# A change to a kernel

A Trainium2 kernel in raw Bass. Each change is traced through the code before it is run; then its result is given, and at the end why.

## The inputs

From the reference program:

~~~python
kernel_name = 'mk_macaron_d2_jaxref_r8_3be298'
~~~

The reference program's inputs, by name, type and shape:

~~~text
L0_attn_x: float32 [1, 1024, 256]
L0_attn_Wq: float32 [256, 256]
L0_attn_bq: float32 [256]
L0_attn_Wk: float32 [256, 256]
L0_attn_bk: float32 [256]
L0_attn_Wv: float32 [256, 256]
L0_attn_bv: float32 [256]
L0_attn_Wo: float32 [256, 256]
L0_attn_bo: float32 [256]
L0_ffn_w1: float32 [1024, 256]
L0_ffn_b1: float32 [1024]
L0_ffn_w2: float32 [256, 1024]
L0_ffn_b2: float32 [256]
L1_attn_in_proj_weight: float32 [1024, 256]
L1_attn_conv1d_weight: float32 [512, 4]
L1_attn_x_proj_weight: float32 [160, 512]
L1_attn_dt_proj_weight: float32 [512, 128]
L1_attn_dt_proj_bias: float32 [512]
L1_attn_A_log: float32 [512, 16]
L1_attn_D: float32 [512]
L1_attn_out_proj_weight: float32 [256, 512]
L1_ffn_centroids: float32 [16, 256]
L1_ffn_gate_bias: float32 [16]
L1_ffn_wg_s: float32 [256, 256]
L1_ffn_wu_s: float32 [256, 256]
L1_ffn_wd_s: float32 [256, 256]
L1_ffn_wg: float32 [16, 256, 128]
L1_ffn_wu: float32 [16, 256, 128]
L1_ffn_wd: float32 [16, 128, 256]
~~~

## The kernel

This version passes the check below. Parts that the changes do not touch are left out, as marked.

~~~python
from contextlib import ExitStack
import numpy as np
import concourse.bass as bass
from concourse import mybir
F = mybir.dt.float32
R = mybir.dt.float32r
BF = mybir.dt.bfloat16
U32 = mybir.dt.uint32
ALU = mybir.AluOpType
ACT = mybir.ActivationFunctionType
AX = mybir.AxisListType.X
P = 128
S = 1024
D = 256
NT = S // P
CH = 512
NCH = S // CH
TC = CH // P
# ... lines 19 to 21 left out
DN = 16
NE = 16
# ... lines 24 to 26 left out
CONST = {}
# ... lines 28 to 34 left out
class Line:
# ... lines 36 to 57 left out
    def last(self):
        return (self.sem.name, self.sem, self.n) if self.n else None
class Slots:
    def __init__(self, items):
        self.free = [(i, []) for i in items]
    def get(self):
        return self.free.pop(0)
    def put(self, item, *tokens):
        self.free.append((item, list(tokens)))
class Area:
    def __init__(self, t, n):
        self.t, self.n, self.at = t, n, 0
    def take(self, n):
        a = self.at
        self.at += n
        assert self.at <= self.n, (self.at, self.n)
        return self.t[:, a:a + n]
def build(nc, d):
    ctx = ExitStack()
    with ctx:
# ... lines 78 to 89 left out
        XN = sb("XN", [P, 2, 2, NCH, CH], R)
        HOT = sb("HOT", [P, 32], R)
        TRI = sb("TRI", [P, 2 * P], BF)
        SM = sb("SM", [P, 320], F)
# ... lines 94 to 101 left out
        dve = Line(nc.vector, sem("s_dve"))
# ... lines 103 to 105 left out
        def cst(name):
            a, n = CONST[name]
            return C[:, a:a + n]
        ident = cst("ident")
        identb, maskS, maskT = (BC16[:, i * P:(i + 1) * P] for i in range(3))
        class Chan:
            def __init__(self, name):
                self.sem, self.n = sem(name), 0
            def __call__(self, out, in_, *tokens):
                sp.wait(*tokens)
                self.n += 16
                nc.sync.dma_start(out, in_).then_inc(self.sem, 16)
                return (self.sem.name, self.sem, self.n)
        def everyone():
            return [x.last for x in lines]
        banks = Slots([PS[:, i, :] for i in range(8)])
        def mm(out, lhsT, rhs, start, stop, *tokens, inc=False, skip=False):
            return pe(lambda e: e.matmul(out, lhsT, rhs, start=start, stop=stop, skip_group_check=skip),
                      *tokens, inc=inc)
        def group(out, pairs, *tokens, start=True, stop=True, skip=False):
            t = None
            for i, (a, b) in enumerate(pairs):
                t = mm(out, a, b, start and i == 0, stop and i == len(pairs) - 1,
                       *(tokens if i == 0 else ()), inc=i == len(pairs) - 1, skip=skip)
            return t
        def three(a, b):
            return [(a[0], b[0]), (a[1], b[0]), (a[0], b[1])]
# ... lines 133 to 135 left out
        def split(hi, lo, src, *tokens, on=None):
            on = on or act
            if on is act:
                t1 = act(lambda e: e.activation(hi, src, ACT.Copy), *tokens)
            else:
                t1 = on(lambda e: e.tensor_copy(hi, src), *tokens)
            t2 = dve(lambda e: e.tensor_tensor(lo, src, hi.bitcast(F), ALU.subtract), t1, *tokens)
            return [t1, t2]
# ... lines 144 to 155 left out
        t_hot = dve(lambda e: e.tensor_copy(HOT[:, :], cst("hot")), t_c)
        def quantize():
            fa = Area(FA, NFA)
            out = []
            for i, (name, Q, n) in enumerate((("w1", W1Q, 2), ("w2", W2Q, 8))):
# ... lines 161 to 169 left out
                t1 = dve(lambda e: e.memset(ones1, 1.0))
                t = mm(bk[:, 0:1], ones1, s[:, 0:1], True, True, t, t1, *fr, inc=True)
                t = dve(lambda e: e.tensor_scalar(s[:, 1:2], bk[:, 0:1], 1.0 / (FF * D), 0.7, ALU.mult, ALU.mult), t)
                banks.put(bk, t)
                t = dve(lambda e: e.tensor_scalar(s[:, 2:3], s[:, 1:2], -1.0, None, ALU.mult), t)
                t = dve(lambda e: e.tensor_scalar(tmp, w, s[:, 2:3], None, ALU.is_le), t)
                t = dve(lambda e: e.scalar_tensor_tensor(Qf, w, s[:, 1:2], tmp, ALU.is_ge, ALU.subtract), t)
                out.append(t)
            return out
        t_w1q, t_w2q = quantize()
        b2h = SM[:, 8:8 + 256]
        t_b2h = pool(lambda e: e.tensor_scalar(b2h, cst("b2"), 0.5, None, ALU.mult), t_c)
# ... lines 182 to 184 left out
        def norm(ch, tmps, st, t_in, t_xnfree, pair=False):
            tk = []
            for i in range(TC):
                t = ch * TC + i
                a = dve(lambda e: e.bn_stats(st[:, i * 6:i * 6 + 6], X[:, t, :]), t_in[t], t_xnfree)
                tk.append(dve(lambda e: e.bn_aggr(st[:, 24 + 2 * i:26 + 2 * i], st[:, i * 6:i * 6 + 6]), a))
            mv = st[:, 24:32].rearrange("p (t c) -> p t c", c=2)
            rs = st[:, 32:36]
            a = pool(lambda e: e.tensor_scalar(rs, mv[:, :, 1], EPS, None, ALU.add), tk)
            a = pool(lambda e: e.tensor_tensor(rs, rs, mhalf, ALU.pow), a, t_eps)
            if pair:
                bp, f0 = banks2.get()
                b0, b1, f1 = bp[:, 0, :], bp[:, 1, :], []
            else:
                b0, f0 = banks.get()
                b1, f1 = banks.get()
            for i in range(TC):
                t = ch * TC + i
                tmp, fr = tmps.get()
                n = dve(lambda e: e.tensor_scalar(tmp, X[:, t, :], st[:, 24 + 2 * i:25 + 2 * i], rs[:, i:i + 1],
                                                  ALU.subtract, ALU.mult), a, *fr)
                tr(b0[:, i * P:i * P + P], tmp[:, 0:P], n, t_c, *f0, inc=False)
                p = tr(b1[:, i * P:i * P + P], tmp[:, P:2 * P], *f1)
                tmps.put(tmp, p)
            out = []
            for k, b in ((0, b0), (1, b1)):
                tt = split(XN[:, 0, k, ch, :], XN[:, 1, k, ch, :], b, p, t_xnfree)
                if not pair:
                    banks.put(b, *tt)
                out += tt
            if pair:
                banks2.put(bp, *out)
            return out, n
        def xn(k, ch, a=0, b=CH):
            return (XN[:, 0, k, ch, a:b], XN[:, 1, k, ch, a:b])
        def ffn0(t_in):
            bar = everyone()
            ra, fa = Area(RA, NRA), Area(FA, NFA)
            H = [ra.take(8 * CH).rearrange("p (f n) -> p f n", f=8) for _ in range(2)]
            t_hfree = [None] * 8
            hs = Slots([fa.take(CH) for _ in range(4)])
            tmps = Slots([fa.take(D) for _ in range(4)])
            sts = [fa.take(40) for _ in range(NCH)]
# ... lines 228 to 230 left out
            for ch in range(NCH):
                st = sts[ch]
                t_xn, t_n = norm(ch, tmps, st, t_in, None)
                Hh, Hl = H
                xa = X[:, ch * TC:ch * TC + TC, :]
                t_b = pool(lambda e: e.tensor_tensor(xa, xa, b2h.unsqueeze(1).broadcast_to([P, TC, D]), ALU.add),
# ... lines 237 to 239 left out
                def down(f):
                    for i in range(TC):
                        acc, fr = accs[i]
                        t = group(acc[:, 0:D], [(Hh[:, f, i * P:i * P + P], W2Q[:, f, :]),
# ... lines 244 to 247 left out
                    t_hfree[f] = t
                for f in range(8):
                    bk, fr = banks.get()
                    ps = [(W1Q[:, k, f * P:f * P + P], x) for k in range(2) for x in xn(k, ch)]
                    t = group(bk, ps, t_xn, t_w1q, *fr)
                    h, fh = hs.get()
                    b1 = cst("b1")[:, f:f + 1]
                    t = act(lambda e: e.activation(h, bk, ACT.Gelu, bias=b1), t, *fh)
                    banks.put(bk, t)
                    tt = split(Hh[:, f, :], Hl[:, f, :], h, t, t_hfree[f], on=dve)
                    hs.put(h, *tt)
                    t_h.append(tt)
                    if f:
                        down(f - 1)
                down(7)
                for i in range(TC):
                    acc, t = accs[i]
                    xt = X[:, ch * TC + i, :]
                    t = dve(lambda e: e.scalar_tensor_tensor(xt, acc[:, 0:D], 0.5, xt, ALU.mult, ALU.add), t, t_b)
# ... lines 267 to 272 stand in the diff
        ch_w = [Chan("s_wst0"), Chan("s_wst1")]
        def attention(t_in):
            bar = everyone()
            for ln in lines:
                ln.wait(bar)
            ra, fa = Area(RA, NRA), Area(FA, NFA - 3072)
            Wq = [ra.take(1536).rearrange("p (k n) -> p k n", k=2) for _ in range(2)]
            Wo = [ra.take(512).rearrange("p (k n) -> p k n", k=2) for _ in range(2)]
            KT = ra.take(8 * S).rearrange("p (j n) -> p j n", j=8)
            QT = ra.take(8 * CH).rearrange("p (j n) -> p j n", j=8)
            Qall = ra.take(TC * 1024)
            kk = ra.take(2048)
            Ks = Slots([kk[:, 0:1024], kk[:, 1024:2048]])
            V = fa.take(8 * 512).rearrange("p (t n) -> p t n", t=8)
            PT = Slots([fa.take(CH) for _ in range(16)])
            LAG = 2
            sets = Slots([])
            set0 = (fa.take(512), fa.take(512), fa.take(512))
            raw = fa.take(512)
            sts_ = [fa.take(40) for _ in range(NCH)]
# ... lines 293 to 299 left out
            t_wq = split(Wq[0].rearrange("p k n -> p (k n)"), Wq[1].rearrange("p k n -> p (k n)"), wst[0], t, on=dve)
            t = ch_w[1](wst[1][:, 0:512], d["o"], bar)
            t_wo = split(Wo[0].rearrange("p k n -> p (k n)"), Wo[1].rearrange("p k n -> p (k n)"), wst[1][:, 0:512], t, on=dve)
            t_wst = [t_wq[1], t_wo[1]]
            sets.free = [(set0, []), (set1, list(t_wst))]
            t_attfree = list(t_wst)
            pads = []
            Qv = Qall.bitcast(F).rearrange("p (t h c) -> p (t h) c", t=TC, c=64)
            pads.append(pool(lambda e: e.memset(Qv[:, :, 32:48], 0.0)))
            zq = pool(lambda e: e.memset(QT.bitcast(F), 0.0))
            kv = kk.bitcast(F).rearrange("p (t h c) -> p (t h) c", t=2, c=64)
            pads.append(pool(lambda e: e.memset(kv[:, :, 32:34], -1.0)))
            pads.append(pool(lambda e: e.memset(kv[:, :, 34:48], 0.0)))
            vv = V.rearrange("p t (h c) -> p (t h) c", c=32)
            pads.append(pool(lambda e: e.memset(vv[:, :, 16:17], 1.0)))
            pads.append(pool(lambda e: e.memset(vv[:, :, 17:32], 0.0)))
# ... lines 316 to 318 left out
            def keys(t, i, ks, tg):
                bk, fr = banks2.get()
                for jj in range(8):
                    p = tr(bk[:, jj // 4, (jj % 4) * P:(jj % 4) * P + P], ks[:, jj * P:jj * P + P].bitcast(F),
                           tg, *fr, inc=jj == 7)
# ... lines 324 to 326 left out
                if i % 2:
                    tk = act(lambda e: e.activation(dst, src, ACT.Copy), p)
# ... lines 329 to 331 left out
                shared["kt"].append(tk)
            def project(ch):
                qkv0, f0_ = sets.get()
                tmps = Slots([qkv0[1][:, 0:256], qkv0[1][:, 256:512], qkv0[2][:, 0:256], qkv0[2][:, 256:512]])
                tmps.free = [(x, list(f0_)) for x, _ in tmps.free]
                t_xn, t_n = norm(ch, tmps, sts_[ch], t_in, None, pair=True)
                sets.put(qkv0, *[f for _, f in tmps.free])
                xa = X[:, ch * TC:ch * TC + TC, :]
                bo = cst("bo").unsqueeze(1).broadcast_to([P, TC, D])
                t_b = pool(lambda e: e.tensor_tensor(xa, xa, bo, ALU.add), t_n, t_c)
# ... lines 342 to 346 left out
                yield
                for i in range(TC):
# ... lines 349 to 351 left out
                    m0 = group(bk[:, 0, :], [p for k in range(2) for p in three(A[k], [w[:, k, 0:512] for w in Wq])],
                               t_xn, t_wq, *fr)
                    m1 = group(bk[:, 1, 0:256], [p for k in range(2) for p in three(A[k], [w[:, k, 512:768] for w in Wq])])
                    yield
                    st, fs = sets.get()
                    qk, t1b, t2b = st
                    bq = cst("bqkv")[:, 0:512]
                    bv = cst("bqkv")[:, 512:768].rearrange("p (h c) -> p h c", c=16)
                    r1 = dve(lambda e: e.tensor_tensor(qk, bk[:, 0, :], bq, ALU.add), m0, *fs)
                    vt = V[:, t, :].rearrange("p (h c) -> p h c", c=32)[:, :, 0:16]
                    r2 = dve(lambda e: e.tensor_tensor(vt, bk[:, 1, 0:256].rearrange("p (h c) -> p h c", c=16), bv, ALU.add),
                             m1, pads)
                    banks2.put(bk, r1, r2)
                    cs = cst("CC")[:, t * 16:t * 16 + 16].unsqueeze(1).broadcast_to([P, 32, 16])
# ... lines 366 to 368 left out
                    se = cst("SS")[:, t * 16:t * 16 + 8].unsqueeze(1).broadcast_to([P, 32, 8])
                    so = cst("SS")[:, t * 16 + 8:t * 16 + 16].unsqueeze(1).broadcast_to([P, 32, 8])
# ... lines 371 to 380 left out
                    g1 = act(lambda e: e.activation(K3[:, :, 0:16], rk, ACT.Copy), r, pads, *fk)
                    e1 = act(lambda e: e.activation(Q3[:, :, 0:16], rq, ACT.Copy), z_, shared["qfree"])
                    g2 = act(lambda e: e.activation(K3[:, :, 16:32], rk, ACT.Copy))
# ... lines 384 to 408 left out
            def maxima(ch, g):
# ... lines 410 to 421 left out
                for i in range(TC):
                    w = (ch * TC + i) * P
                    if i % 2 == 0:
                        bk, fr = banks2.get()
                        for u in range(2):
                            m = mm(bk[:, u, :], identb, maskS.unsqueeze(1).broadcast_to([P, 4, P]), True, False, t_c16, tq, kt_, *fr)
                            for s_ in range(4):
                                d0 = w + s_ // 2 * P
                                m = score(bk[:, u, s_ * P:s_ * P + P], i + s_ // 2, 2 * (s_ % 2) + u, d0, d0 + P, False, s_ == 3,
                                          inc=s_ == 3)
# ... lines 432 to 441 left out
                    for h0 in range(0, 4, per):
                        bk, fr = banks2.get()
                        if per == 1:
                            flat = bk.rearrange("p b n -> p (b n)")
                            score(flat[:, 0:512], i, h0, 0, 512, True, True, tq, kt_, *fr)
                            m = score(flat[:, 512:w], i, h0, 512, w, True, True, inc=True)
                            r = dve(lambda e: e.reduce_max(N3[:, i, h0:h0 + 1], flat[:, 0:w], AX), m, t_m)
                        else:
                            for u in range(per):
                                m = score(bk[:, u % 2, (u // 2) * w:(u // 2) * w + w], i, h0 + u, 0, w, True, True, tq, kt_,
                                          *fr, inc=u == per - 1)
# ... lines 453 to 456 left out
                        rs_.append(r)
                        yield
                r = dve(lambda e: e.tensor_tensor(M, M, Mn, ALU.max), rs_)
                a = dve(lambda e: e.tensor_copy(Q4[:, :, 4 * g:4 * g + 4, 32], M3), r)
                b = dve(lambda e: e.tensor_tensor(Q4[:, :, 4 * g:4 * g + 4, 33], M3, Q4[:, :, 4 * g:4 * g + 4, 32].bitcast(F),
                                                  ALU.subtract), a)
                shared["m"] = b
                yield
                shared["q2", g], shared["qfree"] = turn(ch, g, [a, b], m)
            def heads(ch, g):
                nk = ch * TC + TC
                pend = []
                acc = None
                tq2 = shared["q2", g]
                def pv(kt, slots):
                    c0 = max(0, (kt - ch * TC) * P)
                    for hh in range(4):
                        pt, te = slots[hh]
                        t = mm(acc[0][32 * hh:32 * hh + 32, c0:CH], V[:, kt, (4 * g + hh) * 32:(4 * g + hh) * 32 + 32],
                               pt[:, c0:CH], kt == 0, kt == nk - 1, te, *acc[1], inc=hh == 3)
# ... lines 477 to 479 left out
                for kt in range(nk + LAG):
                    if kt < nk:
                        slots = []
                        c0 = max(0, (kt - ch * TC) * P)
                        for hh in range(4):
                            bk, fr = banksT.get()
                            pt, fp = PT.get()
                            t = mm(bk[:, c0:CH], KT[:, 2 * g + hh // 2, kt * P:kt * P + P], QT[:, 4 * (g % 2) + hh, c0:CH],
                                   True, True, tq2, *fr, inc=True)
                            te = act(lambda e: e.activation(pt[:, c0:], bk[:, c0:], ACT.Exp, scale=0.25), t, *fp)
# ... lines 490 to 494 left out
                            slots.append((pt, te))
                            yield
                        pend.append((kt, slots))
                    if kt >= LAG:
                        if kt == LAG:
                            acc = banks.get()
                        t = pv(*pend.pop(0))
                        yield
# ... lines 503 to 505 left out
                yield
                bk, fr = banksT.get()
                for i in range(TC):
                    p = tr(bk[:, i * P:i * P + P], raw[:, i * P:i * P + P], t, *fr, inc=i == TC - 1)
# ... lines 510 to 514 left out
                a = dve(lambda e: e.tensor_tensor(o4, b4[:, :, :, 0:16], r3.unsqueeze(3).broadcast_to([P, TC, 4, 16]),
                                                  ALU.mult), a, shared["att"])
                shared["rc"] = a
                banksT.put(bk, a)
            def output(ch):
                yield
                bk, fr = banks2.get()
                for i in range(TC):
                    for k in range(2):
                        p = tr(bk[:, k, i * P:i * P + P], att[:, i, k * P:k * P + P], shared["rc"], *fr,
                               inc=i == TC - 1 and k == 1)
                shared["att"] = p
                AT = [XN[:, s_, :, ch, :] for s_ in range(2)]
                tt = split(AT[0], AT[1], bk, p)
                banks2.put(bk, *tt)
                yield
                for i in range(TC):
                    bk, fr = banksT.get()
                    A = [[a[:, k, i * P:i * P + P] for a in AT] for k in range(2)]
                    m = group(bk[:, 0:D], [q for k in range(2) for q in three(A[k], [w[:, k, :] for w in Wo])],
                              tt, t_wo, *fr)
                    xt = X[:, ch * TC + i, :]
                    t = dve(lambda e: e.tensor_tensor(xt, bk[:, 0:D], xt, ALU.add), m, shared["b", ch])
# ... lines 538 to 564 stand in the diff
        nmoe = [0]
        ch_g = [Chan(f"s_g{i}") for i in range(2)]
        ch_y = [Chan(f"s_y{i}") for i in range(2)]
        ch_s = [Chan(f"s_s{i}") for i in range(2)]
        s_scat = sem("s_scat")
        s_gath = [sem(f"s_gath{i}") for i in range(NT)]
        def experts(t_in):
            u_ = nmoe[0]
            nmoe[0] += 1
            bar = everyone()
            for ln in lines:
                ln.wait(bar)
            ra, fa = Area(RA, NRA), Area(FA, NFA)
            Cn = [ra.take(32).rearrange("p (k n) -> p k n", k=2) for _ in range(2)]
            WS = [[ra.take(768) for _ in range(2)] for _ in range(2)]
            H = Slots([[ra.take(CH) for _ in range(2)] for _ in range(3)])
            st_, cen = [fa.take(40) for _ in range(NCH)], fa.take(32)
            XT = fa.take(NT * D).rearrange("p (t n) -> p t n", t=NT)
            tmps = Slots([XT[:, i, :] for i in range(NT)])
            bufs = Slots([fa.take(CH) for _ in range(4)])
            small = Area(fa.take(1100), 1100)
            xin = Slots([fa.take(WB * D) for _ in range(2)])
            yout = Slots([fa.take(WB * D) for _ in range(2)])
            xts = Slots([fa.take(2 * D) for _ in range(2)])
            hb = Slots([fa.take(2 * P) for _ in range(2)])
            sg = Slots([fa.take(2 * P) for _ in range(2)])
            hts = Slots([fa.take(2 * P) for _ in range(2)])
            yg = Slots([fa.take(D) for _ in range(4)])
            sts = [bufs.free[0][0], None]
            sts = [fa.take(768) for _ in range(2)]
            t = ch_w[0](cen, d["cen"], bar)
            t_cn = split(Cn[0].rearrange("p k n -> p (k n)"), Cn[1].rearrange("p k n -> p (k n)"), cen, t, on=dve)
            t_ws = []
            for n in range(2):
                t = ch_s[n](sts[n], d["we"][n], bar)
                t_ws.append(split(WS[n][0], WS[n][1], sts[n], t, on=dve))
            t_xns, t_n = [], []
            for ch in range(NCH):
                t_xn, tn = norm(ch, tmps, st_[ch], t_in, None)
                t_xns.append(t_xn)
                t_n.append(tn)
            bk, fr = banks.get()
            for ch in range(NCH):
                for i in range(TC):
                    A = [xn(k, ch, i * P, i * P + P) for k in range(2)]
                    o = (ch * TC + i) * 16
                    m = group(bk[:, o:o + 16], [q for k in range(2) for q in three(A[k], [w[:, k, :] for w in Cn])],
# ... lines 612 to 620 left out
            cmp_ = bufs.free[0][0][:, 0:NB * 16].rearrange("p (b e) -> p b e", e=16)
# ... lines 622 to 625 left out
            gb = cst("gb").unsqueeze(1).broadcast_to([P, NT, 16])
            b = dve(lambda e: e.tensor_tensor(bi, aff, gb, ALU.add), a)
            tops = [dve(lambda e: e.max(top[:, i, :], bi[:, i, :]), b) for i in range(NT)]
            ixs = [dve(lambda e: e.max_index(ix[:, i, :], top[:, i, :], bi[:, i, :]), tops[i]) for i in range(NT)]
            io = cst("iota")[:, 0:16].unsqueeze(1).broadcast_to([P, NT, 16])
            c1 = dve(lambda e: e.tensor_tensor(o1, io, ix[:, :, 0:1].broadcast_to([P, NT, 16]), ALU.is_equal), ixs)
            c2 = dve(lambda e: e.tensor_tensor(o2, io, ix[:, :, 1:2].broadcast_to([P, NT, 16]), ALU.is_equal), ixs)
            c = dve(lambda e: e.tensor_tensor(mb, o1, o2, ALU.add), c1, c2)
            bk, fr = banks.get()
            for t in range(NT):
                ps = [(TRI[:, P:2 * P], mb[:, u, :]) for u in range(t)] + [(TRI[:, 0:P], mb[:, t, :])]
                group(bk[:, t * 16:t * 16 + 16], ps, c, t_tri, *fr)
            m = group(bk[:, 128:144], [(TRI[:, P:2 * P], mb[:, u, :]) for u in range(NT)])
            accs = [banks.get() for _ in range(4)]
            fin = [None] * NT
            def down(n, ch, hh, tt):
                for i in range(TC):
                    t = ch * TC + i
                    acc, f_ = accs[t // 2]
                    o = acc[:, (t % 2) * D:(t % 2) * D + D]
                    fin[t] = group(o, three([x[:, i * P:i * P + P] for x in hh], [x[:, 512:768] for x in WS[n]]), tt,
                                   *(f_ if n == 0 else ()), start=n == 0 and t % 2 == 0, stop=n == 1, skip=True)
                H.put(hh, fin[t])
            def gateup(n, ch):
# ... lines 650 to 653 left out
                mg = group(bg, [q for k in range(2) for q in three([x[:, k * 256:k * 256 + P] for x in w], X2[k])],
                           t_ws[n], t_xns[ch], *fg)
                mu = group(bu, [q for k in range(2) for q in three([x[:, k * 256 + P:k * 256 + 2 * P] for x in w], X2[k])], *fu)
                s_, fs = bufs.get()
                t = act(lambda e: e.activation(s_, bg, ACT.Silu), mg, *fs)
                banks.put(bg, t)
                return n, ch, bu, mu, s_, t
            def middle(n, ch, bu, mu, s_, t):
# ... lines 662 to 666 left out
                tt = split(hh[0], hh[1], h, t, *fhh, on=dve)
                bufs.put(h, *tt)
                return n, ch, hh, tt
            cb, cf = bufs.get()
# ... lines 671 to 710 left out
            g1 = gateup(0, 1)
            m0 = middle(*g0)
            g2 = gateup(1, 0)
# ... lines 714 to 729 left out
            t_ld, t_st = {}, []
# ... lines 731 to 733 left out
            def fetch(gi):
                a, b = groups[gi]
                x_, f_ = xin.get()
# ... lines 737 to 758 left out
            def stage2(pi, xt, t):
# ... lines 760 to 771 left out
                h_, fh = hb.get()
# ... lines 773 to 775 left out
                h3 = h_.rearrange("p (u n) -> p u n", u=2)
                q = act(lambda e: e.activation(s3[:, 0:nn, :], b3[:, 0:nn, 0, :], ACT.Silu), m, *fs)
                q = dve(lambda e: e.tensor_tensor(h3[:, 0:nn, :], s3[:, 0:nn, :], b3[:, 0:nn, 1, :], ALU.mult), q, *fh)
                banks.put(bk, q)
                sg.put(s_, q)
                return regs, h_, q
            def stage3(pi, regs, h_, q):
                a, b = pairs[pi]
                bk, fr = banks.get()
                for u in range(b - a):
                    p = tr(bk[:, u * P:u * P + P], h_[:, u * P:u * P + P], q, *fr, inc=u == b - a - 1)
                hb.put(h_, p)
# ... lines 788 to 792 left out
            def stage4(pi, regs, ht, t):
                a, b = pairs[pi]
                bk, fr = banks.get()
                for u in range(a, b):
                    v = regs[u - a]
                    m = mm(bk[:, (u - a) * D:(u - a) * D + D], ht[:, (u - a) * P:(u - a) * P + P],
                           WE[:, bass.ds(v + 512, 256)], True, True, t, *fr, inc=u == b - 1)
# ... lines 800 to 806 left out
                if pi % 2:
                    t = act(lambda e: e.activation(y_[:, o:o + w], bk[:, 0:w], ACT.Copy), m, *fy)
# ... lines 809 to 811 left out
                outs.setdefault(("t", gi), []).append(t)
                if b % WB == 0 or b == NB:
# ... lines 814 to 817 left out
                    t_st.append(t)
            q1, q2, q3 = {}, {}, {}
            for i in range(len(pairs) + 3):
                if i < len(pairs):
                    q1[i] = stage1(i)
                if 0 <= i - 1 < len(pairs):
                    q2[i - 1] = stage2(i - 1, *q1.pop(i - 1))
                if 0 <= i - 2 < len(pairs):
                    q3[i - 2] = stage3(i - 2, *q2.pop(i - 2))
                if 0 <= i - 3 < len(pairs):
                    stage4(i - 3, *q3.pop(i - 3))
            t_gxfree[0] = [gs[-1][1], gs[-2][1]]
            pool.wait(t_st)
            t_out = [None] * NT
            for t in range(NT):
                ys_ = []
                for ii in (i1, i2):
                    y_, f_ = yg.get()
                    pool.wait(*f_)
                    nc.gpsimd.indirect_dma_start(y_, None, GY, bass.IndirectOffsetOnAxis(ap=ii[:, t:t + 1], axis=0))\
                        .then_inc(s_gath[t], 16)
                    ys_.append(y_)
                tg = (s_gath[t].name, s_gath[t], 32 * (u_ + 1))
                xt = X[:, t, :]
                a = dve(lambda e: e.scalar_tensor_tensor(xt, ys_[0], wt1[:, t:t + 1], xt, ALU.mult, ALU.add), tg, t_x1[t], t_w1)
                yg.put(ys_[0], a)
                a = dve(lambda e: e.scalar_tensor_tensor(xt, ys_[1], wt2[:, t:t + 1], xt, ALU.mult, ALU.add), a, t_w2)
# ... lines 845 to 849 left out
        def mamba(t_in):
# ... lines 851 to 853 left out
            ra, fa = Area(RA, NRA), Area(FA, NFA - 3072)
            def wsplit(name, n, i):
                out = [ra.take(n) for _ in range(2)]
                tk = []
                for a in range(0, n, 1536):
                    b = min(n, a + 1536)
                    t = ch_w[i % 2](wst[i % 2][:, 0:b - a], d[name][:, a:b], bar, wst_free[i % 2])
                    tt = split(out[0][:, a:b], out[1][:, a:b], wst[i % 2][:, 0:b - a], t, on=dve)
                    wst_free[i % 2] = tt
                    tk += tt
                    i += 1
                return out, tk, i
            wst_free = [None, None]
            Wi, t_wi, i = wsplit("in", 2048, 0)
            Wx, t_wx, i = wsplit("xp", 768, i)
            Wd, t_wd, i = wsplit("dt", 512, i)
            Wp, t_wp, i = wsplit("outw", 1024, i)
            XC2 = [W1Q[:, :, :].rearrange("p a b -> p (a b)").rearrange("p (m n) -> p m n", m=4),
                   W2Q[:, :, :].rearrange("p a b -> p (a b)").rearrange("p (m n) -> p m n", m=4)]
# ... lines 873 to 885 stand in the diff
            sbb = Slots(w6[0:3])
            shc = Slots(w6[3:6])
            for s_ in (sbb, shc):
                s_.free = [(i, wst_free) for i, _ in s_.free]
# ... lines 890 to 982 stand in the diff
                        tc[n + 1] = bring_c(n + 1)
# ... lines 984 to 990 stand in the diff
                    for m in range(4):
# ... lines 992 to 1044 stand in the diff
                if not self.own:
                    raise AssertionError
                return self.own.pop(0)
            def put(self, bk, *tokens):
                self.own.append((bk, list(tokens)))
        banks2 = Pairs()
        banksT = Slots([])
        def lend():
            frs = {}
            got = [banks.get() for _ in range(8)]
            for b, f in got:
                frs[b.offset] = (b, f)
            order = sorted(frs)
            lst = [frs[o] for o in order]
            banks2.own = [(PS[:, 2 * i:2 * i + 2, :], lst[2 * i][1] + lst[2 * i + 1][1]) for i in range(2)]
            banksT.free = lst[4:7]
            banks.put(lst[7][0], *lst[7][1])
        def unlend():
            for bk, f in banks2.own:
# ... lines 1064 to 1066 left out
            for b, f in banksT.free:
# ... lines 1068 to 1070 left out
        t_gx = Chan("s_gz")(GX.rearrange("(b p) d -> p b d", p=P), zt.unsqueeze(1).broadcast_to([P, NB, D]), t_zero, t_w2q)
# ... lines 1072 to 1079 left out
        WE = sb("WE", [P, NE * 768], F)
        RA = sb("RB", [P, NRA], R)
        FA = sb("FB", [P, NFA], F)
        wst = stage_of()
        t_we = [Chan(f"s_we{i}")(WE[:, i * 3072:i * 3072 + 3072], d["wr"][:, i * 3072:i * 3072 + 3072], everyone())
# ... lines 1085 to 1089 left out
        co = Chan("s_out")
# ... lines 1091 to 1093 left out
def layout(i):
# ... lines 1095 to 1098 left out
    perm = np.array([h * 16 + c for h in range(NH) for c in list(range(0, 16, 2)) + list(range(1, 16, 2))])
# ... lines 1100 to 1112 left out
    def rows(v):
        return np.broadcast_to(np.asarray(v)[None, :], (P, len(v)))
# ... lines 1115 to 1120 left out
    parts = {
        "ident": np.eye(P, dtype=f), "CC": CC, "SS": SS, "iota": rows(np.arange(32, dtype=f)),
        "b2": rows(g["L0_ffn_b2"]), "bqkv": rows(bqkv), "bo": rows(g["L0_attn_bo"]),
        "b1": cols(g["L0_ffn_b1"], 8), "cw": cols(g["L1_attn_conv1d_weight"], 4),
        "dtb": cols(g["L1_attn_dt_proj_bias"], 4), "Alog": cols(g["L1_attn_A_log"], 4),
        "Dp": cols(g["L1_attn_D"], 4), "gb": rows(g["L1_ffn_gate_bias"]), "hot": hot,
    }
    cst = np.concatenate([parts[n] for n in CONST], axis=1)
# ... lines 1129 to 1131 left out
    we = []
    for s in range(2):
        we.append((wgs[:, s * P:s * P + P], wus[:, s * P:s * P + P], wds[s * P:s * P + P]))
    for e in range(NE):
        we.append((g["L1_ffn_wg"][e], g["L1_ffn_wu"][e], g["L1_ffn_wd"][e]))
    we = np.stack([np.concatenate([a_[0:P], b_[0:P], a_[P:], b_[P:], c_], axis=1) for a_, b_, c_ in we])
    return {
        "x": np.ascontiguousarray(x.reshape(NT, P, D).transpose(1, 0, 2)),
        "cst": np.ascontiguousarray(cst.astype(f)),
# ... lines 1141 to 1160 left out
~~~

## The check

Each version is built for the chip and then run in the instruction-level simulator with its race detector on. The run must end, and the outputs must be finite and agree with the reference within bounds. A version can fail by a data race, a semaphore race, a deadlock, NaN or inf, wrong values, a read of memory that it has not written, or a refusal by the build. The simulator fills memory that was never written with NaN and refuses most reads of bytes that still belong to an earlier tile. The race detector takes semaphore waits and drains, with what follows from them, as order. Queue order serves between TensorE's matmuls and transposes, except in the row-tile case below; on another engine it does not order a compute instruction's write after an earlier compute instruction's read, whatever the distance. It also counts as data races, when nothing orders them, two engines on one PSUM bank and 32-partition quadrant, reads included; two matmuls from different row tiles of one tiling mode into one bank and quadrant; and two Pool instructions in which different Q7 cores both read or both write the same 16 partitions, the cores being counted from each operand's start partition. A wait on an engine's compute instruction covers its earlier compute instructions. Most reads of SBUF or PSUM bytes last written under another tensor's name are refused, padding included.

## Change 1, to the kernel above

~~~diff
--- before.py
+++ after.py
@@ -267,6 +267,19 @@
                     banks.put(acc, t)
                     t_out[ch * TC + i] = t
             return t_out
+        def chain(*gens):
+            for g_ in gens:
+                yield from g_
+        def weave(*gens):
+            live_ = [[g_, n_, 0.0] for g_, n_ in gens]
+            while live_:
+                for x in list(live_):
+                    x[2] += x[1]
+                    while x[2] >= 1:
+                        x[2] -= 1
+                        if next(x[0], live_) is live_:
+                            live_.remove(x)
+                            break
         def stage_of():
             return [FA[:, NFA - 3072:NFA - 1536], FA[:, NFA - 1536:NFA]]
         wst = stage_of()
@@ -538,27 +551,14 @@
                     banksT.put(bk, t)
                     t_out[ch * TC + i] = t
                     yield
-            def chain(*gens):
-                for g_ in gens:
-                    yield from g_
-            def weave(*gens):
-                live_ = [[g_, n_, 0.0] for g_, n_ in gens]
-                while live_:
-                    for x in list(live_):
-                        x[2] += x[1]
-                        while x[2] >= 1:
-                            x[2] -= 1
-                            if next(x[0], live_) is live_:
-                                live_.remove(x)
-                                break
             weave((project(0), 1))
             weave((maxima(0, 0), 1))
             for g in range(3):
                 weave((maxima(0, g + 1), 1), (heads(0, g), 1))
-            weave((chain(heads(0, 3), output(0)), 1), (project(1), 2))
+            weave((chain(heads(0, 3), output(0)), 1), (project(1), 0.6))
             weave((maxima(1, 0), 1))
             for g in range(3):
-                weave((maxima(1, g + 1), 0.6), (heads(1, g), 1))
+                weave((maxima(1, g + 1), 0.5), (heads(1, g), 1))
             weave((heads(1, 3), 1))
             weave((output(1), 1))
             return t_out
@@ -873,13 +873,12 @@
             DT = [ra.take(CH) for _ in range(2)]
             BCt = ra.take(CH)
             tmps = Slots([fa.take(D) for _ in range(2)])
-            st_ = fa.take(40)
+            sts = [b2h[:, 40 * c_:40 * c_ + 40] for c_ in range(2)]
             st64 = fa.take(128)
             xr = fa.take(4 * 516).rearrange("p (m n) -> p m n", m=4)
-            xc = fa.take(4 * CH).rearrange("p (m n) -> p m n", m=4)
-            sz = fa.take(4 * CH).rearrange("p (m n) -> p m n", m=4)
-            dl = fa.take(4 * CH).rearrange("p (m n) -> p m n", m=4)
-            uu = fa.take(4 * CH).rearrange("p (m n) -> p m n", m=4)
+            wa = Area(WE, NE * 768)
+            xc, sz, dl, uu = zip(*[[a_.take(4 * CH).rearrange("p (m n) -> p m n", m=4) for _ in range(4)] for a_ in (wa, fa)])
+            BCs = [BCt, XN[:, 0, 0, 1, :]]
             w6 = [FA[:, NFA - 3072 + CH * i:NFA - 3072 + CH * i + CH] for i in range(6)]
             bs = Slots([fa.take(CH) for _ in range(2)])
             sh = Slots([fa.take(CH) for _ in range(4)])
@@ -890,93 +889,115 @@
             state, An = st64[:, 0:64], st64[:, 64:128]
             t_an = act(lambda e: e.activation(An, cst("Alog"), ACT.Exp), t_c)
             t_an = dve(lambda e: e.tensor_scalar(An, An, -1.0, None, ALU.mult), t_an)
-            t_z = dve(lambda e: e.memset(xr[:, :, 0:3], 0.0))
             t_st = dve(lambda e: e.memset(state, 0.0))
             t_out = [None] * NT
-            t_xc2 = t_dt = t_bc = t_y = t_xr = None
-            for ch in range(NCH):
-                t_xn, _ = norm(ch, tmps, st_, t_in, None)
+            W3 = [w.rearrange("p (k n) -> p k n", k=2) for w in Wi]
+            X3 = [w.rearrange("p (k n) -> p k n", k=4) for w in Wx]
+            D3 = [w.rearrange("p (m n) -> p m n", m=4) for w in Wd]
+            P3 = [w.rearrange("p (k n) -> p k n", k=4) for w in Wp]
+            cw = cst("cw")
+            xns = [norm(ch, tmps, sts[ch], t_in, None)[0] for ch in range(NCH)]
+            got, free = {}, {"xr": None, "xc2": None, "dt": None}
+            def enter(ch):
                 if ch:
-                    t_z = dve(lambda e: e.tensor_copy(xr[:, :, 0:3], xr[:, :, 512:515]), t_xr)
-                t_xr, t_xc, t_sz = [], [], []
-                W3 = [w.rearrange("p (k n) -> p k n", k=2) for w in Wi]
+                    t_z = dve(lambda e: e.tensor_copy(xr[:, :, 0:3], xr[:, :, 512:515]), free["xr"])
+                else:
+                    t_z = dve(lambda e: e.memset(xr[:, :, 0:3], 0.0))
+                tr_, tc_, tz_, tx_ = [], [], [], []
                 for m in range(8):
                     bk, fr = banks.get()
                     g = group(bk, [q for k in range(2) for q in three([w[:, k, m * P:m * P + P] for w in W3], xn(k, ch))],
-                              t_xn, t_wi, *fr)
+                              xns[ch], t_wi, *fr)
                     if m < 4:
                         a = act(lambda e: e.activation(xr[:, m, 3:515], bk, ACT.Copy), g, t_z)
-                        banks.put(bk, a)
-                        cw = cst("cw")
-                        v = xc[:, m, :]
-                        a = dve(lambda e: e.tensor_scalar(v, xr[:, m, 0:512], cw[:, 4 * m:4 * m + 1], None, ALU.mult), a, t_z, t_y)
-                        for w in range(1, 4):
-                            a = dve(lambda e: e.scalar_tensor_tensor(v, xr[:, m, w:w + 512], cw[:, 4 * m + w:4 * m + w + 1],
-                                                                     v, ALU.mult, ALU.add), a)
-                        t_xr.append(a)
-                        a = act(lambda e: e.activation(v, v, ACT.Silu), a)
-                        tt = split(XC2[0][:, m, :], XC2[1][:, m, :], v, a, t_xc2, on=dve)
-                        t_xc.append([a] + tt)
+                        tx_.append(a)
                     else:
-                        a = act(lambda e: e.activation(sz[:, m - 4, :], bk, ACT.Silu), g, t_y)
-                        banks.put(bk, a)
-                        t_sz.append(a)
-                X3 = [w.rearrange("p (k n) -> p k n", k=4) for w in Wx]
-                bd, fd = banks.get()
-                bb, fb = banks.get()
+                        a = act(lambda e: e.activation(sz[ch][:, m - 4, :], bk, ACT.Silu), g)
+                        tz_.append(a)
+                    banks.put(bk, a)
+                    yield
+                for w in range(4):
+                    for m in range(4):
+                        v = xc[ch][:, m, :]
+                        c_ = cw[:, 4 * m + w:4 * m + w + 1]
+                        if w == 0:
+                            tc_.append(dve(lambda e: e.tensor_scalar(v, xr[:, m, 0:512], c_, None, ALU.mult), tx_[m], t_z))
+                        else:
+                            tc_[m] = dve(lambda e: e.scalar_tensor_tensor(v, xr[:, m, w:w + 512], c_, v, ALU.mult, ALU.add), tc_[m])
+                    yield
+                free["xr"] = list(tc_)
+                got["x", ch] = [act(lambda e, v=xc[ch][:, m, :]: e.activation(v, v, ACT.Silu), tc_[m]) for m in range(4)]
+                got["z", ch] = tz_
+                yield
+            def steps_of(ch, ring):
+                t_xc = []
+                for m in range(4):
+                    v = xc[ch][:, m, :]
+                    t_xc.append(split(XC2[0][:, m, :], XC2[1][:, m, :], v, got["x", ch][m], free["xc2"], on=dve))
+                    yield
+                bd, fd = ring.get()
                 g1 = group(bd, [q for k in range(4) for q in three([w[:, k, 0:P] for w in X3], [x[:, k, :] for x in XC2])],
                            t_xc, t_wx, *fd)
-                g2 = group(bb[0:64, :], [q for k in range(4) for q in three([w[:, k, P:P + 64] for w in X3], [x[:, k, :] for x in XC2])],
-                           *fb)
-                t_xc2 = g2
-                t_dd = split(DT[0], DT[1], bd, g1, t_dt)
-                banks.put(bd, *t_dd)
-                a = act(lambda e: e.activation(BCt[0:64, :], bb[0:64, :], ACT.Copy), g2, t_bc)
-                t_bb = dve(lambda e: e.tensor_tensor(BCt[32:64, :], bb[32:64, :], BCt[32:64, :].bitcast(F), ALU.subtract), a)
-                banks.put(bb, t_bb)
-                D3 = [w.rearrange("p (m n) -> p m n", m=4) for w in Wd]
+                t_dd = split(DT[0], DT[1], bd, g1, free["dt"])
+                ring.put(bd, *t_dd)
+                yield
+                bb, fb = ring.get()
+                g2 = group(bb[0:64, :], [q for k in range(4) for q in three([w[:, k, P:P + 64] for w in X3],
+                                                                            [x[:, k, :] for x in XC2])], *fb)
+                free["xc2"] = g2
+                bc = BCs[ch]
+                a = act(lambda e: e.activation(bc[0:64, :], bb[0:64, :], ACT.Copy), g2)
+                t_bb = dve(lambda e: e.tensor_tensor(bc[32:64, :], bb[32:64, :], bc[32:64, :].bitcast(F), ALU.subtract), a)
+                ring.put(bb, t_bb)
+                got["b", ch] = t_bb
+                yield
                 dd = []
                 for m in range(4):
-                    bk, fr = banks.get()
+                    bk, fr = ring.get()
                     g = group(bk, three([w[:, m, :] for w in D3], DT), t_dd, t_wd, *fr)
                     b = cst("dtb")[:, m:m + 1]
-                    v = dl[:, m, :]
-                    u = uu[:, m, :]
-                    a = act(lambda e: e.activation(v, bk, ACT.Abs, bias=b), g, t_y)
-                    r = act(lambda e: e.activation(u, bk, ACT.Relu, bias=b), g, t_y)
-                    banks.put(bk, a, r)
+                    v, u = dl[ch][:, m, :], uu[ch][:, m, :]
+                    a = act(lambda e: e.activation(v, bk, ACT.Abs, bias=b), g)
+                    r = act(lambda e: e.activation(u, bk, ACT.Relu, bias=b), g)
+                    ring.put(bk, a, r)
                     dd.append((v, u, a, r))
-                t_dt = g
+                    yield
+                free["dt"] = g
                 ee = [act(lambda e, v=v: e.activation(v, v, ACT.Exp, scale=-1.0), a) for v, u, a, r in dd]
+                yield
                 ll = [act(lambda e, v=v: e.activation(v, v, ACT.Ln, bias=1.0), x) for (v, u, a, r), x in zip(dd, ee)]
+                yield
                 t_dl, t_u = [], []
                 for m in range(4):
                     v, u, _, r = dd[m]
                     a = dve(lambda e: e.tensor_tensor(v, v, u, ALU.add), ll[m], r)
                     t_dl.append(a)
-                    t_u.append(dve(lambda e: e.tensor_tensor(u, v, xc[:, m, :], ALU.mult), a, t_xc[m]))
-                ys = [banks.get() for _ in range(4)]
-                ab = Slots([banks.get() for _ in range(2)])
-                cb, cfree = banks.get()
-                bb, bfree = banks.get()
-                gy = [None] * 4
+                    t_u.append(dve(lambda e: e.tensor_tensor(u, v, xc[ch][:, m, :], ALU.mult), a, got["x", ch][m]))
+                    yield
+                got["dl", ch], got["u", ch] = t_dl, t_u
+            def states(ch, ys, ab, cb, ring):
+                t_bb, t_dl, t_u = got["b", ch], got["dl", ch], got["u", ch]
+                bc = BCs[ch]
+                cb, cfree = cb
                 live = {}
                 pend = []
+                gy = got["y", ch] = [None] * 4
                 def spread_b(n):
-                    return mm(bb, HOT[0:64, n:n + 1].broadcast_to([64, P]), BCt[0:64, :], True, True, t_bb, t_hot,
-                              *live.get("b", bfree), inc=True)
-                def store_b(g):
+                    bb, f_ = ring.get()
+                    return bb, mm(bb, HOT[0:64, n:n + 1].broadcast_to([64, P]), bc[0:64, :], True, True, t_bb, t_hot,
+                                  *f_, inc=True)
+                def store_b(bb, g):
                     s_, f_ = bs.get()
                     t = act(lambda e: e.activation(s_, bb, ACT.Copy), g, *f_)
-                    live["b"] = [t]
+                    ring.put(bb, t)
                     return s_, t
                 def bring_c(n):
-                    return mm(cb, HOT[0:64, 16 + n:17 + n].broadcast_to([64, P]), BCt[0:64, :], True, True,
+                    return mm(cb, HOT[0:64, 16 + n:17 + n].broadcast_to([64, P]), bc[0:64, :], True, True,
                               *live.get("c", cfree), inc=True)
                 def close():
-                    n, m, h_, t3, gC = pend.pop(0)
+                    n, m, h_, t3 = pend.pop(0)
                     c_, fc_ = shc.get()
-                    t4 = dve(lambda e: e.tensor_tensor(c_, h_, cb, ALU.mult), t3, gC(), *fc_)
+                    t4 = dve(lambda e: e.tensor_tensor(c_, h_, cb, ALU.mult), t3, tc[n], *fc_)
                     sh.put(h_, t4, live.get("s"))
                     live["c"] = [t4]
                     if m == 3 and n + 1 < DN:
@@ -984,7 +1005,7 @@
                     yb, fy = ys[m]
                     gy[m] = mm(yb, ident, c_, n == 0, n == DN - 1, t4, *(fy if n == 0 else ()), inc=True)
                     shc.put(c_, gy[m])
-                nb = store_b(spread_b(0))
+                nb = store_b(*spread_b(0))
                 tc = {0: bring_c(0)}
                 for n in range(DN):
                     Bs, t_B = nb
@@ -992,53 +1013,70 @@
                         if m == 0 and n + 1 < DN:
                             gb = spread_b(n + 1)
                         k = 16 * m + n
-                        (a_, _), fa_ = ab.get()
-                        fa_ = fa_ or _
-                        t1 = act(lambda e: e.activation(a_, dl[:, m, :], ACT.Exp, scale=An[:, k:k + 1]), t_dl[m], t_an, *fa_)
+                        a_, fa_ = ab.get()
+                        t1 = act(lambda e: e.activation(a_, dl[ch][:, m, :], ACT.Exp, scale=An[:, k:k + 1]), t_dl[m], t_an, *fa_)
                         b_, fb_ = sbb.get()
-                        t2 = pool(lambda e: e.tensor_tensor(b_, uu[:, m, :], Bs, ALU.mult), t_u[m], t_B, *fb_)
+                        t2 = pool(lambda e: e.tensor_tensor(b_, uu[ch][:, m, :], Bs, ALU.mult), t_u[m], t_B, *fb_)
                         h_, fh_ = sh.get()
                         init = state[:, k:k + 1] if ch else 0.0
                         t3 = dve(lambda e: e.tensor_tensor_scan(h_, a_, b_, init, ALU.mult, ALU.add), t1, t2, t_st, *fh_)
-                        ab.put((a_, _), t3)
+                        ab.put(a_, t3)
                         sbb.put(b_, t3)
                         if len(pend) == 2:
                             close()
-                        if m == 2 and n + 1 < DN:
-                            nb = store_b(gb)
+                        if m == 1 and n + 1 < DN:
+                            nb = store_b(*gb)
                         if ch + 1 < NCH:
                             live["s"] = dve(lambda e: e.tensor_copy(state[:, k:k + 1], h_[:, CH - 1:CH]), t3)
-                        pend.append((n, m, h_, t3, lambda n=n: tc[n]))
+                        pend.append((n, m, h_, t3))
+                        if m > 0:
+                            yield
                     bs.put(Bs, t2)
                 while pend:
                     close()
-                t_bc = pe.last
-                t_st = live.get("s")
-                for x in ((cb, live["c"]), (bb, live["b"])):
-                    banks.put(x[0], *x[1])
-                for (a_, _), f in ab.free:
-                    banks.put(a_, *f)
-                t_y, t_ys = [], []
+                got["s", ch] = live.get("s")
+                got["c"] = live["c"]
+            def gate(ch, ys):
+                got["ys", ch], out = [], []
                 for m in range(4):
                     yb, _ = ys[m]
-                    u = uu[:, m, :]
-                    a = dve(lambda e: e.scalar_tensor_tensor(u, xc[:, m, :], cst("Dp")[:, m:m + 1], yb, ALU.mult, ALU.add), gy[m])
-                    banks.put(yb, a)
-                    a = dve(lambda e: e.tensor_tensor(u, u, sz[:, m, :], ALU.mult), a, t_sz[m])
-                    tt = split(XC2[0][:, m, :], XC2[1][:, m, :], u, a, t_xc2, on=dve)
-                    t_ys.append(tt)
-                    t_y += [a] + tt
-                P3 = [w.rearrange("p (k n) -> p k n", k=4) for w in Wp]
+                    u = uu[ch][:, m, :]
+                    a = dve(lambda e: e.scalar_tensor_tensor(u, xc[ch][:, m, :], cst("Dp")[:, m:m + 1], yb, ALU.mult, ALU.add),
+                            got["y", ch][m])
+                    out.append((yb, [a]))
+                    a = dve(lambda e: e.tensor_tensor(u, u, sz[ch][:, m, :], ALU.mult), a, got["z", ch][m])
+                    got["ys", ch].append(split(XC2[0][:, m, :], XC2[1][:, m, :], u, a, free["xc2"]))
+                return out
+            def leave(ch, ring):
                 for i in range(TC):
-                    bk, fr = banks.get()
+                    bk, fr = ring.get()
                     g = group(bk[:, 0:D], [q for k in range(4) for q in three([x[:, k, i * P:i * P + P] for x in XC2],
-                                                                              [w[:, k, :] for w in P3])], t_ys, t_wp, *fr)
+                                                                              [w[:, k, :] for w in P3])], got["ys", ch], t_wp, *fr)
                     xt = X[:, ch * TC + i, :]
                     a = dve(lambda e: e.tensor_tensor(xt, bk[:, 0:D], xt, ALU.add), g)
-                    banks.put(bk, a)
+                    ring.put(bk, a)
                     t_out[ch * TC + i] = a
-                t_xc2 = g
-                t_y.append(g)
+                    yield
+                free["xc2"] = g
+            weave((chain(enter(0), steps_of(0, banks)), 1), (enter(1), 0.4))
+            ys = [banks.get() for _ in range(4)]
+            ab = Slots([])
+            ab.free = [banks.get() for _ in range(2)]
+            cb = banks.get()
+            weave((states(0, ys, ab, cb, banks), 1), (steps_of(1, banks), 0.4))
+            t_st = got["s", 0]
+            ys = gate(0, ys)
+            weave((states(1, ys, ab, (cb[0], got["c"]), banks), 1), (leave(0, banks), 0.2))
+            got["we"] = [Chan(f"s_wf{i}")(WE[:, i * 4096:i * 4096 + 4096], d["wr"][:, i * 4096:i * 4096 + 4096], got["ys", 0])
+                         for i in range(2)]
+            banks.put(cb[0], *got["c"])
+            for b_, f_ in ab.free:
+                banks.put(b_, *f_)
+            for b_, f_ in gate(1, ys):
+                banks.put(b_, *f_)
+            for _ in leave(1, banks):
+                pass
+            t_we.extend(got["we"])
             return t_out
         class Pairs:
             def get(self):
~~~

### Trace

1. The diff, hunk by hunk.
- `chain` and `weave` move from `attention` to build scope, bodies unchanged.
- `attention`: weave rates change (project(1) 2 to 0.6, maxima(1, g+1) 0.6 to 0.5).
- `mamba` storage: `sts` are 40-column slices of `b2h`. `xc, sz, dl, uu` become pairs, chunk 0 in `WE` and chunk 1 in `FA`. `BCs[1]` is `XN[:, 0, 0, 1, :]`. `xr` stays a single buffer.
- `mamba` body: both `norm` calls come first; generators `enter`, `steps_of`, `states`, `leave` and the function `gate` replace the chunk loop. Tokens go through `got` and `free`.
- Tail: `WE[:, 0:8192]` is reloaded through Chans `s_wf0` and `s_wf1`, and `t_we` is extended.

2. Space. `wa` takes 4 × 2048 = 8192 of 16 × 768 = 12288 columns. `fa` takes the same 8192 for its four arrays as before, and 40 fewer for `st_`. `zip(*[[...], [...]])` gives `xc = (WE part, FA part)`, so `xc[ch]` indexes the chunk. `sts` needs columns 0 to 79 of the 256 in `b2h`. Space closes.

3. Does the attention weave break a program-order dependency? In the last chunk-0 weave, `project(1)` now runs slower beside `heads(0, 3)` and `output(0)`. Both generators are still drained before `weave((maxima(1, 0), 1))`. Slot use inside them depends on partly omitted lines. The slower `maxima(1, g+1)` also finishes before the next `heads(1, g+1)`. Nothing printed here fails.

4. Is `BCs[1]` overwritten while `enter(1)` still reads `xn(0, 1)`? Its only writer is `steps_of(1)`, created after the first weave has drained `enter(1)`. The ACT copy waits on `g2`, a later matmul than every `enter(1)` matmul, and a wait on an engine's compute instruction covers its earlier compute instructions. Closed.

5. Does the `WE` reload overtake readers of chunk 0's arrays? The Chan waits on `got["ys", 0]`. Its ACT halves cover the `dl[0]` exponentials, and its DVE halves cover the reads of `uu[0]`, `xc[0]` and `sz[0]`. Pool's reads of `uu[0]` finish before the scans (t2 into t3), then t4, `gy[m]`, and the gate's first DVE operation. Closed. How the experts wait on `t_we` is in omitted lines.

6. Chunk 0 and chunk 1 share `xr`. In the old loop chunk 1's `t_z` was issued after chunk 0 had been fully emitted, with `t_xr` naming its convolutions. The new code has:
`t_z = dve(lambda e: e.tensor_copy(xr[:, :, 0:3], xr[:, :, 512:515]), free["xr"])`
The only setter is `free["xr"] = list(tc_)`, reached in `enter` after 8 projection yields and 4 convolution yields. The initial value is `"xr": None`. Is the setter reached in `enter(0)` before `enter(1)` reads the dictionary?

7. Running `weave((chain(enter(0), steps_of(0, banks)), 1), (enter(1), 0.4))` by hand.
- Round 1: the chain credit is 1, so `enter(0)` emits the memset of `xr[:, :, 0:3]` and m = 0, with ACT writing `xr[:, 0, 3:515]`. The credit of `enter(1)` is 0.4.
- Round 2: `enter(0)` m = 1; credit 0.8.
- Round 3: `enter(0)` m = 2; credit 1.2, so `enter(1)` takes its first step.

At that step `enter(0)` has made 3 of its 12 yields ahead of the setter, so `free["xr"]` is still None. The copy is issued on DVE with no token.

8. What orders that DVE copy after the ACT writes it reads? It reads columns 512 to 514 of all four m. ACT writes m = 0, 1, 2 in `activation(xr[:, m, 3:515], bk, ACT.Copy)`, whose tokens sit in the local `tx_` of `enter(0)` and, through `banks.put(bk, a)`, in `banks`. The first DVE operation that waits on `tx_[m]` is the w = 0 convolution, issued from round 9 on. DVE's last waits on ACT before the copy come from the `split` calls of the two `norm` calls, and those ACT instructions precede the `xr` writes. The Trainium skill's architecture page says that engines run independently and meet only through semaphores. So the ACT writes and the DVE read touch the same SBUF bytes with nothing between them.

9. Could another path carry the order? The ACT write waits on `t_z` of chunk 0 (the memset), which orders memset before ACT write, the opposite direction. The banks used by m = 0 to 2 lead to PE waits on older tokens, not to a DVE wait. The row m = 3 has not been written by `enter(0)` even in issue order at round 3, so the copied tail for that row is stale as well.

10. The damage goes on. In the same step `enter(1)` runs its m = 0 group, and ACT writes chunk 1 into `xr[:, 0, 3:515]`, waiting on `g` and its own `t_z`. Chunk 0's convolution over `xr[:, 0, 0:512]` is issued at round 9. It waits on `tx_[0]` from chunk 0, while its input already has a second ACT write queued. `enter(1)` also steps at rounds 5, 8 and 10, overwriting m = 1, 2, 3. Chunk 0 convolves chunk 1's projections, and its zero prefix has been replaced by the copied tail. Values would be wrong even under a lucky timing.

11. Would the stale m = 3 read be a never-written read instead? Columns 2700 to 2702 of `FA` are involved (512 + 128 + 3 × 516 + 512). If `experts` has run before on this tensor, its `bufs` slots cover them. The call order is in omitted lines, so this stays secondary.

12. Remaining places, briefly. In the second weave, `ys` takes 4 banks, `ab` 2 and `cb` 1, leaving one free bank. `spread_b` takes it at m = 0 and `store_b` returns it at m = 1 before a yield. There is no yield at m = 0, so `steps_of(1)` never finds the ring empty. Its own gets are returned before each yield. No deadlock is seen. `gate` writes `XC2` after `free["xc2"]`, which `steps_of(1)` has set by then.

13. Weighing. The unordered DVE read of `xr[:, :, 512:515]` against ACT writes is present on every schedule, because the token is None when the code is emitted. Wrong values follow from the same cause, but the race detector should meet the unordered pair first. The forecast is a data race on `xr` between ACT and DVE at the first step of `enter(1)`.

Verdict before the run: it fails with a data race (chance of passing: 4 in 100).

### Result

The version failed with a data race.

~~~text
RaceCondition: Single-core race (core 0)
WRITE(FB) without proper synchronization with prior op WRITE(FB) which is DVE instruction #604, but this WRITE is only synchronized with DVE instructions through #601.
Prior Instruction I-6090 : DVE Memset out=[dt.float32@FB_set+640:[[17088, 128], [516, 4], [1, 3]]] mode=Const constant=0  update:S[s_dve]++1
Current Instruction I-6118 : DVE TensorCopy out=[dt.float32@FB_set+640:[[17088, 128], [516, 4], [1, 3]]] in=[dt.float32@FB_set+1152:[[17088, 128], [516, 4], [1, 3]]]  update:S[s_dve]++1
~~~

## Trying a fix

Step 7 found it: token None. I-6118 is that copy, I-6090 the chunk 0 memset, both writing `xr` at FB+640; the copy waits through DVE #601, not #604. `enter(0)` must set `free["xr"]` first; a second `xr` needs 2064 more columns.

~~~diff
--- before.py
+++ after.py
@@ -1059,5 +1059,7 @@
                     yield
                 free["xc2"] = g
-            weave((chain(enter(0), steps_of(0, banks)), 1), (enter(1), 0.4))
+            for _ in enter(0):
+                pass
+            weave((steps_of(0, banks), 1), (enter(1), 0.4))
             ys = [banks.get() for _ in range(4)]
             ab = Slots([])
~~~

With `enter(0)` drained, the copy waits on all four last convolutions, which cover the memset and the ACT writes; chunk 1's ACT writes wait on the copy. `enter(1)` still overlaps `steps_of(0)`, no space is added, and each bank is returned before a yield. The remaining risk is a hidden fault in the later weaves or in how left-out lines of `experts` use the reloaded `WE`; the printed tokens look closed, so a pass is likely. Chance of passing: 88 in 100.

The patched version passed the check.

The run confirms that the first reported pair is gone and that no second fault is reported in the patched version in the simulator; the patched version was not run on a chip. It is a cure. It gives up the overlap of `enter(1)` with `enter(0)`. A second `xr` would fit in `WE` (8192 + 2064 of 12288 columns), but it would not be enough alone. The copy of chunk 0's tail must still be issued after chunk 0's ACT writes to all four rows and wait on them, and the reload of `WE[:, 0:8192]` would have to cover the extra columns too. "each bank is returned before a yield" holds for `enter` and `steps_of`; `ys`, `ab` and `cb` stay held across the yields of `states`.

## Why change 1 failed

The deciding rule comes from the message: DVE queue order does not put the copy's write after the memset's write to the same bytes, so a wait is needed between the two. Before the change, the chunk loop emitted all of chunk 0 first, so chunk 1's copy waited on the finished convolutions in `t_xr`.

A chip would be harmed (not run). Whatever the fate of the reported pair, the copy takes row m = 3 before chunk 0's write to it is even issued, and ACT overwrites `xr[:, 0, 3:515]` with chunk 1 with no wait on chunk 0's convolution. The Trainium skill's architecture page says engines meet only through semaphores.

The trace in hindsight. The forecast of a data race was right. Steps 6 and 7 decided it, and the recount agrees with them. Step 13 is false on the reported pair: "a data race on `xr` between ACT and DVE". The message names two DVE writes. Step 9 mentions the memset but weighs it only against the ACT write. The ACT pair of step 8 and the clobbering of step 10 are still real by the code, though no run shows them. The patched version has neither, since `enter(0)` is fully emitted before `enter(1)` starts. Its pass also agrees with step 12, and with steps 4 and 5 as far as the simulator goes. Steps 3, 5 and 11 lean partly on left-out lines and say so. No run settles the never-written read of step 11.

To carry over. When a sequential chunk loop becomes woven generators, run the weave credits by hand to the first step of the later generator, and check that each token it reads from shared state has been set by then. For a buffer both chunks write, include same-engine write pairs such as a memset and a copy.
